# A change to a kernel

A Trainium2 kernel in raw Bass. Each change is traced through the code before it is run; then its result is given, and at the end why.

## The inputs

From the reference program:

~~~python
kernel_name = 'mk_sandwich_d2_jaxref_r8_0ad864'
~~~

The reference program's inputs, by name, type and shape:

~~~text
L0_attn_hidden_states: float32 [4, 256, 512]
L0_attn_Wq: float32 [512, 512]
L0_attn_Wkv: float32 [512, 32]
L0_attn_Wo: float32 [512, 512]
L0_ffn_W: float32 [512, 512]
L0_ffn_bias: float32 [512]
L0_ffn_A: float32 [16, 16, 512]
L0_ffn_Bf: float32 [16, 512, 16]
L0_ffn_coeffs: float32 [16]
L0_ffn_scales: float32 [16]
L1_attn_Wq: float32 [4096, 512]
L1_attn_Wk: float32 [1024, 512]
L1_attn_Wv: float32 [1024, 512]
L1_attn_Wo: float32 [512, 4096]
L1_ffn_W_gate: float32 [1376, 512]
L1_ffn_W_up: float32 [1376, 512]
L1_ffn_W_down: float32 [512, 1376]
~~~

## The kernel

This version passes the check below. Parts that the changes do not touch are left out, as marked.

~~~python
from contextlib import ExitStack
import numpy as np
import concourse.bass as bass
from concourse import mybir
F32 = mybir.dt.float32
F32R = mybir.dt.float32r
F16 = mybir.dt.float16
BF16 = mybir.dt.bfloat16
ALU = mybir.AluOpType
ACT = mybir.ActivationFunctionType
P = 128
NB, TB = 4, 256
BT = TB // P
NT = NB * BT
D = 512
KD = D // P
# ... lines 17 to 23 left out
NEXP, RANK = 16, 16
ER = NEXP * RANK // P
NG, HG, HD1 = 8, 4, 128
SC1 = HD1 ** -0.5
QW = HG * HD1
GW = QW + 2 * HD1
F = 1376
FT = (F + P - 1) // P
# ... lines 32 to 35 left out
def rope_tables():
# ... lines 37 to 45 left out
    cos, sin = np.cos(freqs), np.sin(freqs)
    return (np.concatenate([cos, cos]).astype(np.float32),
            np.concatenate([-sin, sin]).astype(np.float32))
def constants():
    q, c = np.arange(P)[:, None], np.arange(2 * P)[None, :]
    hidden = np.where(c - P > q, np.float32(MASKED), np.float32(0))
    cos, sin = rope_tables()
# ... lines 53 to 60 left out
    engine.nop(nofuse=True)
class Norm:
# ... lines 63 to 84 left out
    def inverse(self, pool, b, minus_half):
        pool.wait_ge(self.var_ready, b + 1)
        pool.tensor_tensor(self.rstd[:, :], self.var_eps[:, :], minus_half, ALU.pow)\
            .then_inc(self.rstd_ready, 1)
# ... lines 89 to 93 left out
def split_product(pe, out, left, right, first, last):
    (lh, ll), (rh, rl) = left, right
    pe.matmul(out, lh, rh, start=first, stop=False)
    pe.matmul(out, lh, rl, start=False, stop=False)
    return pe.matmul(out, ll, rh, start=False, stop=last)
def layer0(nc, dram, keep, X, ps, consts):
    ident, minus_half, consts_in = consts["ident"], consts["minus_half"], consts["in"]
    ctx = ExitStack()
    sb = lambda name, shape, dt: ctx.enter_context(nc.sbuf_tensor(name, shape, dt))
    sem = lambda name: nc.semaphore(name).__enter__()
    pair = lambda name, shape: [sb(f"{name}_{x}", shape, F32R) for x in ("hi", "lo")]
# ... lines 105 to 107 left out
    ln1, ln2, ln3, ln4 = (Norm(f"ln{n}", keep, sem) for n in (1, 2, 3, 4))
    def weight(name, shape):
        hi = sb(f"{name}_hi", shape, F32R)
# ... lines 111 to 116 left out
    a_raw = sb("a_raw", [P, ER, D], F32)
    bf_raw = sb("bf_raw", [P, ER, D], F32)
    wq_raw, wq = weight("wq0", [P, KD, D])
    wkv_raw, wkv = weight("wkv0", [P, KD, P + HD0])
    gate_w = sb("gate_w", [P, 2, ER], F32)
    gate_p = sb("gate_p", [P, ER], F32)
# ... lines 123 to 141 left out
    probT = [sb(f"probT0_{x}", [P, 4, SW], F16) for x in ("hi", "lo")]
    x_in = [sem(f"x_in{b}") for b in range(NB)]
    wq_in, kv_in, wo_in, wf_in, small_in = (sem(n) for n in ("wq_in", "kv_in", "wo_in", "wf_in", "small_in"))
    wq_hi, wq_lo, wkv_hi, wkv_lo = (sem(n) for n in ("wq_hi", "wq_lo", "wkv_hi", "wkv_lo"))
    wo_hi, wo_lo, wf_hi, wf_lo = (sem(n) for n in ("wo_hi", "wo_lo", "wf_hi", "wf_lo"))
    gate_done, bf_scaled, adapters_done, w_eff_done = (sem(n) for n in ("gate_done", "bf_scaled", "adapters_done", "w_eff_done"))
# ... lines 148 to 156 left out
    ffn_done, biased, x2_done = (sem(n) for n in ("ffn_done0", "biased0", "x2_done0"))
# ... lines 158 to 160 left out
    AT = {"out": LAG_V - 1, "oT": LAG_V + 1, "oT_out": LAG_V + 2, "wo": LAG_V + 3, "n2": LAG_V + 7, "a2": 12, "x1": 13, "n3": 14,
# ... lines 162 to 169 stand in the diff
        return ps[bank][:, :].rearrange("p (k n) -> p k n", k=KD)
    def xrow(b, t):
        return X[:, b * BT + t, :]
    def sync(sp):
        tiled = lambda name: dram[name].rearrange("(k p) n -> p k n", p=P)
# ... lines 175 to 184 left out
    def sync_consts(act):
        act.dma_start(distance[:, :], dram["distance"]).then_inc(small_in, 16)
        act.dma_start(slot_rows[:, :], dram["slot_rows"]).then_inc(small_in, 16)
        act.dma_start(gate_w[:, :, :], dram["gate_w"]).then_inc(small_in, 16)
        act.dma_start(bias_b[:, :], dram["bias0"].partition_broadcast(P)).then_inc(small_in, 16)
    def split_in_place(pl, raw, parts, hi_done, lo_done):
        pl.tensor_scalar(parts[0][:, :, :], raw[:, :, :], 1.0, 1.0, ALU.mult, ALU.mult).then_inc(hi_done, 1)
        pl.wait_ge(hi_done, 1)
# ... lines 193 to 200 stand in the diff
        split_v(pl, 0)
        copy_v(pl, 0)
        ln1.inverse(pl, 1, minus_half[:, 0:BT])
        pl.wait_ge(wo_in, 16)
# ... lines 205 to 238 left out
    def scalar(act):
# ... lines 240 to 245 left out
        act_kv(act, 0)
# ... lines 247 to 253 stand in the diff
        act_batch(act, NB - 1, True, False)
        for step in range(LAG_V):
# ... lines 256 to 268 left out
    def act_qT(act, b, j):
        n = 2 * j
        act.wait_ge(qT_done, b * QG + n + 1)
        if past(b, 1):
            act.wait_ge(s_done, (b - 1) * H0 + 4 * n + 4)
        act.activation(qT[:, 2 * n:2 * n + 2, :], ps[6][:, :].rearrange("p (k n) -> p k n", k=2), ACT.Copy)\
           .then_inc(qT_act, 1)
# ... lines 276 to 297 left out
    def act_batch(act, b, tail, prologue):
        for step in range(H0):
# ... lines 300 to 306 left out
            if prologue and step == AT["kv_out"]:
                act_kv(act, b + 1)
            if prologue and step == AT["q0_out"]:
                act_q(act, b + 1, 0)
# ... lines 311 to 318 stand in the diff
        dve.tensor_tensor(lo, source, hi.bitcast(F32), ALU.subtract).then_inc(done, 1)
    def lo_in_place(dve, raw, parts, hi_done, lo_done):
        lo_part(dve, parts[0][:, :, :], parts[1][:, :, :], raw[:, :, :], hi_done, 1, lo_done)
    def vector(dve):
        dve.wait_ge(x_in[0], 16)
# ... lines 324 to 343 stand in the diff
        with dve.Fori(1, NB - 1) as b:
            dve_batch(dve, b, True, True)
        dve_batch(dve, NB - 1, True, False)
        for step in range(LAG_V):
# ... lines 348 to 356 left out
    def dve_xT(dve, b):
        for t in range(BT):
            lo_part(dve, xT[0][:, :, t * P:(t + 1) * P], xT[1][:, :, t * P:(t + 1) * P], turned(6 + t),
                    xT_hi, b * BT + t + 1, xT_lo)
# ... lines 361 to 383 left out
    def dve_qT(dve, b, j):
        n = 2 * j + 1
        dve.wait_ge(qT_done, b * QG + n + 1)
        if past(b, 1):
            dve.wait_ge(s_done, (b - 1) * H0 + 4 * n + 4)
        dve.tensor_copy(qT[:, 2 * n:2 * n + 2, :], ps[7][:, :].rearrange("p (k n) -> p k n", k=2)).then_inc(qT_dve, 1)
# ... lines 390 to 441 left out
    def dve_bias(dve, b, t):
        dve.wait_ge(ffn_done, b * BT + t + 1)
        dve.tensor_tensor(delta[:, t, :], ps[6 + t][:, :], bias_b[:, :], ALU.add).then_inc(biased, 1)
    def dve_n4(dve, b):
        dve.wait_ge(biased, b * BT + BT)
        ln4.moments(dve, b, lambda t: delta[:, t, :], True)
    def dve_a4(dve, b):
# ... lines 449 to 454 stand in the diff
    def dve_batch(dve, b, tail, prologue):
        for step in range(H0):
# ... lines 457 to 464 stand in the diff
            dve_probT(dve, b, step)
            if step == 1 and tail:
# ... lines 467 to 474 stand in the diff
                dve_fT(dve, b - 1, oT_hi, oT_lo)
# ... lines 476 to 508 left out
    def tensor(pe):
# ... lines 510 to 515 left out
        pe.wait_ge(wq_lo, 1)
# ... lines 517 to 524 stand in the diff
        pe_batch(pe, NB - 1, True, False)
        for step in range(LAG_V):
# ... lines 527 to 568 left out
    def pe_qT(pe, b, j):
        if j == 0:
            pe.wait_ge(q_lo, b * BT + BT)
        else:
            pe.wait_ge(qT_act, b * (QG // 2) + j)
            pe.wait_ge(qT_dve, b * (QG // 2) + j)
        for n in (2 * j, 2 * j + 1):
            for c in range(4):
                two, t = 2 * n + c // 2, c % 2
                last = pe.transpose(ps[6 + n % 2][:, c * P:(c + 1) * P],
                                    q_slots[:, t, 2 * two:2 * two + 2, :, :].rearrange("p h s d -> p (h s d)").bitcast(F32),
                                    ident[:, :])
            last.then_inc(qT_done, 1)
    def pe_head(pe, b, step, v_too=False):
# ... lines 583 to 611 left out
        if under_way(b, step, LAG_V):
# ... lines 613 to 618 left out
            for qb, kb, c in ((0, 0, 0), (1, 0, P), (1, 1, 2 * P)):
                for part in range(2):
                    for n in range(3):
# ... lines 622 to 638 stand in the diff
            if last:
                pe.wait_ge(biased, b * BT)
# ... lines 641 to 653 left out
    def pe_x1T(pe, b, shared):
# ... lines 655 to 658 left out
            transpose_tok(pe, tok, t, x1T_done)
# ... lines 660 to 667 stand in the diff
                pe.wait_ge(wo_lo, 1)
                pe_linear(pe, b - 1, wo, oT_lo, wo_done, step - AT["wo"])
            if prologue and step == AT["xT"]:
# ... lines 671 to 675 left out
            if tail and 0 <= step - AT["ffn"] < CHUNKS:
                pe.wait_ge(wf_lo, 1)
                if prologue and step == AT["ffn"] + 2:
# ... lines 679 to 681 left out
            for t in range(BT):
# ... lines 683 to 690 stand in the diff
    def all_chunks(weights, ready, done):
# ... lines 692 to 698 left out
    tail = {"pool_n2": inverse(ln2), "pool_n3": inverse(ln3), "pool_n4": inverse(ln4),
            "act_x1T": lambda act: act_turned(act, last, x1T_done, x1T_hi),
            "dve_n2": lambda dve: dve_n2(dve, last), "dve_a2": lambda dve: dve_a2(dve, last),
            "dve_x1": lambda dve: dve_x1(dve, last), "dve_n3": lambda dve: dve_n3(dve, last),
            "dve_a3": lambda dve: dve_a3(dve, last), "dve_x1T": lambda dve: dve_fT(dve, last, x1T_hi, x1T_lo),
            "dve_bias": bias, "dve_n4": lambda dve: dve_n4(dve, last), "dve_a4": lambda dve: dve_a4(dve, last),
# ... lines 705 to 711 left out
def past(count, n):
    return not isinstance(count, int) or count >= n
# ... lines 714 to 717 left out
class BatchNorm:
# ... lines 719 to 739 left out
    def inverse(self, pool, use, minus_half):
        pool.wait_ge(self.var_ready, use + 1)
        pool.tensor_tensor(self.rstd[:, use % 2, :], self.var_eps[:, use % 2, :], minus_half[:, 0:BT], ALU.pow)\
            .then_inc(self.rstd_ready, 1)
    def apply(self, dve, use, source, target):
        n = use % 2
        dve.wait_ge(self.rstd_ready, use + 1)
        for t in range(BT):
            dve.tensor_scalar(target(t), source(t), self.mv[:, n, t, 0:1], self.rstd[:, n, t:t + 1],
                              ALU.subtract, ALU.mult).then_inc(self.normed, 1)
class Stream:
    def __init__(self, sb, sem, X, XT, acc, ps, ident, minus_half, x2_done):
        self.x2_done = x2_done
        self.X, self.XT, self.acc, self.ps, self.ident, self.minus_half = X, XT, acc, ps, ident, minus_half
        self.post = BatchNorm("post", sb, sem)
# ... lines 755 to 760 stand in the diff
    def rows(self, what, b):
        return lambda t: what[:, b * BT + t, :]
    def post_moments(self, dve, rnd, b):
        self.post.moments(dve, rnd * NB + b, self.rows(self.acc, b))
    def post_apply(self, dve, rnd, b):
        self.post.apply(dve, rnd * NB + b, self.rows(self.acc, b), self.rows(self.acc, b))
    def add(self, engine, rnd, b):
        X, acc = self.X, self.acc
# ... lines 769 to 775 stand in the diff
        else:
            dve.wait_ge(self.x2_done, b * BT + BT)
        self.pre.moments(dve, rnd * NB + b, self.rows(self.X, b))
    def pre_apply(self, dve, rnd, b):
        self.pre.apply(dve, rnd * NB + b, self.rows(self.X, b), lambda t: self.tok[:, b % 2 * BT + t, :])
    def turn(self, pe, rnd, n, bank):
        pe.wait_ge(self.pre.normed, rnd * NT + n + 1)
        for k in range(KD):
            last = pe.transpose(self.ps[bank][:, k * P:(k + 1) * P], self.tok[:, n % (2 * BT), k * P:(k + 1) * P],
                                self.ident[:, :])
        last.then_inc(self.turned, 1)
    def turned_tile(self, bank):
        return self.ps[bank][:, :].rearrange("p (k n) -> p k n", k=KD)
    def hi(self, act, rnd, n, bank):
        act.wait_ge(self.turned, rnd * NT + n + 1)
        act.activation(self.XT[0][:, :, n * P:(n + 1) * P], self.turned_tile(bank), ACT.Copy).then_inc(self.hi_out, 1)
    def lo(self, dve, rnd, n, bank):
        dve.wait_ge(self.hi_out, rnd * NT + n + 1)
        dve.tensor_tensor(self.XT[1][:, :, n * P:(n + 1) * P], self.turned_tile(bank),
                          self.XT[0][:, :, n * P:(n + 1) * P].bitcast(F32), ALU.subtract).then_inc(self.lo_out, 1)
def layer1_attention(nc, dram, keep, stream, XT, acc, ps, consts, tail, room):
# ... lines 797 to 799 left out
    sem = lambda name: nc.semaphore(name).__enter__()
    pair = lambda name, shape: [sb(f"{name}_{x}", shape, F32R) for x in ("hi", "lo")]
    prob, pT, oT, wo = keep["prob"], keep["pT"], keep["oT"], keep["wo"]
    w_raw = sb("w_raw1", [P, KD, GW], F32)
    w = pair("w1", [P, KD, GW])
    wo_raw = sb("wo_raw1", [P, HG, D], F32)
    cos, sin = sb("cos1", [P, TB], F32), sb("sin1", [P, TB], F32)
# ... lines 807 to 810 left out
    k_sum, k_rot = sb("k_sum1", [P, TB], F32), sb("k_rot1", [P, TB], F32)
    q_sum, q_rot = sb("q_sum1", [P, 2, TB], F32), sb("q_rot1", [P, 2, TB], F32)
    vT = sb("vT1", [P, TB], F32)
# ... lines 814 to 820 stand in the diff
    kv_done, vT_out, v_turned, v_hi, v_lo = (sem(n) for n in ("kv_done1", "vT_out1", "v_turned1", "v_hi1", "v_lo1"))
# ... lines 822 to 827 stand in the diff
    def heads(bank):
        return ps[bank][:, :].rearrange("p (h n) -> p h n", h=2)
    def over_pair(table):
        return table[:, :].rearrange("p (a n) -> p a n", a=1).to_broadcast([P, 2, TB])
    def over_groups(engine, step):
        for b in range(NB):
            step(0, b, b > 0, True)
        with engine.Fori(1, NG - 1) as g:
            for b in range(NB):
                step(g, b, True, True)
        for b in range(NB):
# ... lines 839 to 853 stand in the diff
        if past(u, 1):
            pe.wait_ge(v_lo, u)
        xs = slice(b * TB, (b + 1) * TB)
        for c0, o in ((KC, 0), (VC, TB)):
            for n in range(KD):
# ... lines 859 to 874 stand in the diff
    def turn_v(pe, u, b):
        pe.wait_ge(vT_out, u + 1)
        pe.wait_ge(k_cos, u + 1)
        for t in range(BT):
            last = pe.transpose(ps[BM[0]][:, t * P:(t + 1) * P], vT[:, t * P:(t + 1) * P], ident[:, :])
# ... lines 880 to 919 left out
    def more(g):
        return not (isinstance(g, int) and g == NG - 1)
# ... lines 922 to 944 stand in the diff
            scores(pe, u, b, 1)
            if before:
                prob_v(pe, u - 1, pb, 1)
# ... lines 948 to 954 stand in the diff
            scores(pe, u, b, 3)
            if after:
                if nb == 0:
                    pe.wait_ge(qw_lo, g * 2 + 3)
# ... lines 959 to 976 left out
            done, rnd = finishing(g, b)
# ... lines 978 to 988 left out
    def wait_q_left(pe, u, after, t):
        pe.wait_ge(q_cos, u * 2 + 3 + t if after else u * 2 + 1 + t)
# ... lines 991 to 1001 stand in the diff
    def act_wo(act, g):
        act.wait_ge(wo_in, g * 16 + 16)
# ... lines 1004 to 1006 left out
    def swap_halves(act, target, source, done):
        act.activation(target[0:half], source[half:HD1], ACT.Copy).then_inc(done, 1)
        act.activation(target[half:HD1], source[0:half], ACT.Copy).then_inc(done, 1)
    def act_kv(act, u, b):
# ... lines 1011 to 1014 left out
        act.activation(vT[:, :], ps[BM[0]][:, TB:2 * TB], ACT.Copy).then_inc(vT_out, 1)
# ... lines 1016 to 1019 left out
    def act_q(act, u, b, p):
# ... lines 1021 to 1027 stand in the diff
    def act_v_hi(act, u, b):
        act.wait_ge(v_turned, u + 1)
        act.activation(v[b % 2][0][:, :, :], ps[BM[0]][:, 0:TB].rearrange("p (t n) -> p t n", t=BT), ACT.Copy).then_inc(v_hi, 1)
# ... lines 1031 to 1037 left out
    def act_pT(act, u, b, h):
        act.wait_ge(pT_done, u * HG + h + 1)
        act.activation(pT[0][:, h, :], ps[BP[h % 2]][:, 0:SW], ACT.Copy).then_inc(pT_hi, 1)
    def act_o(act, u, b, p):
# ... lines 1042 to 1053 stand in the diff
        act_q_hi(act, 0, 0, 0)
        act_q(act, 0, 0, 1)
# ... lines 1056 to 1059 left out
        def step(g, b, before, after):
            u, nb, pb = g * NB + b, (b + 1) % NB, (b - 1) % NB
            if b == 3 and more(g):
                act_qw(act, g + 1, 1)
            act_exp(act, u, b, 0)
            act_exp(act, u, b, 1)
            if before:
                act_o(act, u - 1, pb, 1)
            if after:
                act_kv(act, u + 1, nb)
            act_exp(act, u, b, 2)
            act_exp(act, u, b, 3)
            if after:
                act_k_hi(act, u + 1, nb)
                if b == 2 and more(g):
                    act_kvw(act, g + 1)
                act_q(act, u + 1, nb, 0)
            act_pT(act, u, b, 0)
            act_pT(act, u, b, 1)
            if after:
                act_q_hi(act, u + 1, nb, 0)
                act_q(act, u + 1, nb, 1)
                act_q_hi(act, u + 1, nb, 1)
                act_v_hi(act, u + 1, nb)
            act_pT(act, u, b, 2)
            act_pT(act, u, b, 3)
            done, rnd = finishing(g, b)
            if done is not None:
                stream.hi(act, rnd, done * BT, BM[0])
            act_o(act, u, b, 0)
            if done is not None:
                stream.hi(act, rnd, done * BT + 1, BM[0])
            if b == 0 and past(g, 1):
                act_wo(act, g)
            if b == 2 and more(g):
                act_qw(act, g + 1, 0)
        over_groups(act, step)
        act_o(act, U - 1, NB - 1, 1)
    def dve_kvw(dve, g):
        dve.wait_ge(kvw_hi, g + 1)
        dve.tensor_tensor(w[1][:, :, 0:QC], w_raw[:, :, 0:QC], w[0][:, :, 0:QC].bitcast(F32), ALU.subtract).then_inc(kvw_lo, 1)
# ... lines 1101 to 1105 left out
    def dve_k_add(dve, u, b):
        dve.wait_ge(k_sin, u + 1)
        dve.wait_ge(k_cos, u + 1)
        dve.tensor_tensor(k_sum[:, :], k_sum[:, :], k_rot[:, :], ALU.add).then_inc(k_added, 1)
    def dve_k_lo(dve, u, b):
        dve.wait_ge(k_hi, u + 1)
        dve.tensor_tensor(k[b % 2][1][:, :], k_sum[:, :], k[b % 2][0][:, :].bitcast(F32), ALU.subtract).then_inc(k_lo, 1)
    def dve_q_cos(dve, u, b, p):
# ... lines 1114 to 1120 stand in the diff
        dve.tensor_tensor(q_sum[:, :, :], q_sum[:, :, :], q_rot[:, :, :], ALU.add).then_inc(q_added, 1)
    def dve_q_lo(dve, u, b, p):
        dve.wait_ge(q_hi, u * 2 + p + 1)
        dve.tensor_tensor(q[b % 2][1][:, 2 * p:2 * p + 2, :], q_sum[:, :, :],
# ... lines 1125 to 1143 left out
    def dve_pT(dve, u, b, h):
        dve.wait_ge(pT_hi, u * HG + h + 1)
        dve.tensor_tensor(pT[1][:, h, :], ps[BP[h % 2]][:, 0:SW], pT[0][:, h, :].bitcast(F32), ALU.subtract).then_inc(pT_lo, 1)
    def dve_o(dve, u, b, p):
        dve.wait_ge(o_hi, u * 2 + p + 1)
        dve.tensor_tensor(oT[1][:, 2 * p:2 * p + 2, :], heads(BO), oT[0][:, 2 * p:2 * p + 2, :].bitcast(F32),
                          ALU.subtract).then_inc(o_lo, 1)
# ... lines 1151 to 1156 stand in the diff
        stream.post_moments(dve, 0, b)
    def vector(dve):
        for b in range(2):
# ... lines 1160 to 1183 stand in the diff
        for p in range(2):
# ... lines 1185 to 1190 stand in the diff
            done, rnd = finishing(g, b)
            if rnd == 0:
                tail["dve_n4"](dve)
            if rnd == 1:
# ... lines 1195 to 1278 left out
    def pool(pl, next_weights):
        stream.pre.inverse(pl, 0, stream.minus_half)
        stream.pre.inverse(pl, 1, stream.minus_half)
# ... lines 1282 to 1294 stand in the diff
            if b == 3 and more(g):
                pool_qw(pl, g + 1, 1)
            if rnd == 0:
                tail["pool_n4"](pl)
            if rnd == 1:
                stream.post.inverse(pl, done, stream.minus_half)
            if after:
                pool_k(pl, u + 1, nb)
            pool_norm(pl, u, b, 0)
            if after:
                pool_q(pl, u + 1, nb, 0)
            pool_norm(pl, u, b, 1)
            if done is not None:
                stream.pre.inverse(pl, rnd * NB + done, stream.minus_half)
            if after:
                pool_q(pl, u + 1, nb, 1)
            if b == 0:
                pool_wo(pl, g)
            if b == 2 and more(g):
                pool_qw(pl, g + 1, 0)
# ... lines 1315 to 1322 left out
def swiglu(nc, dram, stream, XT, acc, ps, room):
    ctx = ExitStack()
    sb = lambda name, shape, dt: ctx.enter_context(nc.sbuf_tensor(name, shape, dt))
    sem = lambda name: nc.semaphore(name).__enter__()
    GU, W = KD * 2 * P, KD * 2 * P + D
    C = 2
    TC = NT // C * P
    raw = [sb(f"ffn_raw{n}", [P, W], F32) for n in range(2)]
    w = [[sb(f"ffn_w{n}_{x}", [P, W], F32R) for x in ("hi", "lo")] for n in range(2)]
    act_gate = sb("act_gate", [P, C, TC], F32)
    h32 = sb("h32", [P, C, TC], F32)
    h = [[sb(f"h{n}_{x}", [P, C, TC], F32R) for x in ("hi", "lo")] for n in range(2)]
    raw_in = [sem(f"ffn_raw_in{n}") for n in range(2)]
    gu_hi, gu_lo, dw_hi, dw_lo = (sem(n) for n in ("gu_hi", "gu_lo", "dw_hi", "dw_lo"))
    gate_done, up_done, gate_out, h_done, h_hi, h_lo = (sem("ffn_" + n) for n in ("gate_done", "up_done", "gate_out", "h_done", "h_hi", "h_lo"))
    down_done, down_added = sem("down_done"), sem("down_added")
# ... lines 1339 to 1347 stand in the diff
            sp.dma_start(raw[f][:, :], dram["ffn_w"][f]).then_inc(raw_in[f], 16)
        with sp.Fori(1, (FT - 1) // 2) as i:
            for n in range(2):
                sp.wait_ge(dw_lo, 2 * i + n - 1)
                sp.dma_start(raw[n][:, :], dram["ffn_w"][2 * i + n]).then_inc(raw_in[n], 16)
        sp.wait_ge(dw_lo, FT - 2)
        sp.dma_start(raw[(FT - 1) % 2][:, :], dram["ffn_w"][FT - 1]).then_inc(raw_in[(FT - 1) % 2], 16)
    def tensor(pe):
        def step(f, n):
            pe.wait_ge(gu_lo, f + 1)
            for c in range(C):
                if isinstance(f, int) and f == 0:
                    if c == 1:
                        for t in range(NT // C, NT):
                            stream.turn(pe, 1, t, t)
                    pe.wait_ge(stream.lo_out, NT + (c + 1) * (NT // C))
                for up, done in ((0, gate_done), (1, up_done)):
                    if past(f, 1):
                        pe.wait_ge(h_done, (f - 1) * C + c + 1)
                    for k in range(KD):
                        cols = slice(k * 2 * P + up * P, k * 2 * P + up * P + P)
                        xs = slice(c * TC, (c + 1) * TC)
# ... lines 1370 to 1390 stand in the diff
                act.wait_ge(gate_done, f * C + c + 1)
                if past(f, 1):
                    act.wait_ge(h_done, (f - 1) * C + c + 1)
                act.activation(act_gate[:, c, :], ps[2 * c][:, :], ACT.Silu).then_inc(gate_out, 1)
                if c == 0 and isinstance(f, int) and f == 0:
                    for t in range(NT // C, NT):
                        stream.hi(act, 1, t, t)
            for c in range(C):
                act.wait_ge(h_done, f * C + c + 1)
                act.activation(h[n][0][:, c, :], h32[:, c, :], ACT.Copy).then_inc(h_hi, 1)
        over_tiles(act, step)
    def vector(dve):
        def step(f, n):
            for c in range(C):
                dve.wait_ge(gate_out, f * C + c + 1)
                dve.wait_ge(up_done, f * C + c + 1)
                if past(f, 1):
                    dve.wait_ge(h_lo, (f - 1) * C + c + 1)
                dve.tensor_tensor(h32[:, c, :], ps[2 * c + 1][:, :], act_gate[:, c, :], ALU.mult).then_inc(h_done, 1)
# ... lines 1410 to 1416 stand in the diff
                dve.wait_ge(down_done, f * NT + t + 1)
                if past(f, 1):
                    dve.wait_ge(down_added, (f - 1) * NT + t + 1)
# ... lines 1420 to 1435 stand in the diff
        stand_apart(pl)
        pl.tensor_scalar(w[n][0][:, cols], raw[n][:, cols], 1.0, 1.0, ALU.mult, ALU.mult).then_inc(hi, 1)
        pl.wait_ge(hi, f + 1)
        pl.tensor_tensor(w[n][1][:, cols], raw[n][:, cols], w[n][0][:, cols].bitcast(F32), ALU.subtract).then_inc(lo, 1)
# ... lines 1440 to 1446 left out
    def pool(pl):
        def step(f, n, ahead=True):
            for c in range(C):
                pl.wait_ge(h_hi, f * C + c + 1)
                pl.tensor_tensor(h[n][1][:, c, :], h32[:, c, :], h[n][0][:, c, :].bitcast(F32), ALU.subtract).then_inc(h_lo, 1)
            if ahead:
                split_down(pl, f + 1, 1 - n)
                split_gate_up(pl, f + 2, n)
# ... lines 1455 to 1458 left out
        with pl.Fori(1, (FT - 3) // 2) as i:
            step(2 * i, 0)
            step(2 * i + 1, 1)
        step(FT - 3, (FT - 3) % 2)
# ... lines 1463 to 1471 stand in the diff
    return {"sync": sync, "first_weights": first_weights, "pool": pool, "scalar": scalar, "vector": vector,
            "tensor": tensor}
def host_layout(inp):
# ... lines 1475 to 1495 left out
    down = np.pad(np.asarray(inp["L1_ffn_W_down"]).T, pad).reshape(FT, P, D)
    a["ffn_w"] = c(np.concatenate([np.concatenate([gate, up], 3).reshape(FT, P, KD * 2 * P), down], 2))
    return a
def build(nc, dram, out):
    with ExitStack() as ctx:
        sb = lambda name, shape, dt: ctx.enter_context(nc.sbuf_tensor(name, shape, dt))
        sem = lambda name: nc.semaphore(name).__enter__()
        X = sb("X", [P, NT, D], F32)
        ident = sb("ident_sb", [P, P], F32)
        minus_half = sb("minus_half", [P, NT], F32)
        ps = [ctx.enter_context(nc.psum_tensor(f"bank{i}", [P, 512], F32)) for i in range(8)]
# ... lines 1507 to 1509 left out
        split = lambda name, shape: [sb(f"{name}_{x}", shape, F32R) for x in ("hi", "lo")]
        early = {"pT": split("pT1", [P, HG, SW]), "oT": split("oT1", [P, HG, TB]), "wo": split("wo1", [P, HG, D]),
                 "prob": sb("prob1", [P, HG, SW], F32)}
        XT = [sb(f"XT_{x}", [P, KD, NB * TB], F32R) for x in ("hi", "lo")]
        acc = sb("acc", [P, NT, D], F32)
        stream = Stream(sb, sem, X, XT, acc, ps, ident, minus_half, l0["x2_done"])
# ... lines 1516 to 1519 left out
        def _(sp):
            sp.dma_start(ident[:, :], dram["ident"]).then_inc(ident_in, 16)
            l0["sync"](sp)
            attention["sync"](sp)
# ... lines 1524 to 1530 stand in the diff
        def _(pl):
            pl.memset(minus_half[:, :], -0.5).then_inc(half_set, 1)
# ... lines 1533 to 1551 left out
def kernel(**inputs):
# ... lines 1553 to 1556 left out
    dram = {name: nc.dram_tensor(f"in_{name}_dram", a.shape, mybir.dt.from_np(a.dtype), kind="ExternalInput").ap()
# ... lines 1558 to 1562 left out
~~~

## The check

Each version is built for the chip and then run in the instruction-level simulator with its race detector on. The run must end, and the outputs must be finite and agree with the reference within bounds. A version can fail by a data race, a semaphore race, a deadlock, NaN or inf, wrong values, a read of memory that it has not written, or a refusal by the build. The simulator fills memory that was never written with NaN and refuses most reads of bytes that still belong to an earlier tile.

## Change 1, to the kernel above

~~~diff
--- before.py
+++ after.py
@@ -162,8 +162,9 @@
           "a3": 15, "x1T": 16, "x1T_out": 17, "ffn": 20, "bias": (22, 24), "n4": 24, "a4": 25, "x2": 27,
           "n1": 7, "a1": 8, "xT": 14, "xT_out": 15, "kv": 18, "kv_out": 20, "v": 21, "q0": 24, "q0_out": 26, "q1": 26, "q1_out": 28,
           "qT": (29, 30, 31, 0), "qT_out": (30, 31, 0, 1)}
+    FIRST_QT, FIRST_QT_OUT = (None, 0, 1, 2), (None, 1, 2, 3)
     CHUNKS = 4
-    MERGE = (6, 8, 10, 12)
+    MERGE = (5, 7, 9, 11)
     def q_bank(t):
         return ps[6 + t][:, :].rearrange("p (h a d) -> p h a d", h=H0, a=1).to_broadcast([P, H0, 2, HD0])
     def turned(bank):
@@ -193,8 +194,8 @@
         pl.tensor_tensor(parts[1][:, :, :], raw[:, :, :], parts[0][:, :, :].bitcast(F32), ALU.subtract)\
           .then_inc(lo_done, 1)
     def pool(pl):
+        ln1.inverse(pl, 0, minus_half[:, 0:BT])
         pl.wait_ge(small_in, 64)
-        ln1.inverse(pl, 0, minus_half[:, 0:BT])
         for h in range(H0):
             pl.tensor_scalar(alibi[:, h, :], distance[:, :], float(slopes[h]) / SC0, 1.0, ALU.mult, ALU.mult)\
               .then_inc(alibi_done, 1)
@@ -247,7 +248,6 @@
         act_q(act, 0, 0)
         act_q(act, 0, 1)
         act_qT(act, 0, 0)
-        act_qT(act, 0, 1)
         act_batch(act, 0, False, True)
         with act.Fori(1, NB - 1) as b:
             act_batch(act, b, True, True)
@@ -311,8 +311,10 @@
             if prologue and step == AT["q1_out"]:
                 act_q(act, b + 1, 1)
             for j, at in enumerate(AT["qT_out"]):
-                if step == at and (j >= 2 or prologue):
+                if step == at and (j < 2 and prologue or j >= 2 and tail):
                     act_qT(act, b if j >= 2 else b + 1, j)
+                if not tail and step == FIRST_QT_OUT[j]:
+                    act_qT(act, 0, j)
             act_exp(act, b, step)
     def lo_part(dve, hi, lo, source, ready, count, done):
         dve.wait_ge(ready, count)
@@ -324,20 +326,14 @@
         ln1.moments(dve, 0, lambda t: xrow(0, t))
         lo_in_place(dve, wkv_raw, wkv, wkv_hi, wkv_lo)
         ln1.apply(dve, 0, lambda t: xrow(0, t), lambda t: x_tok[:, t, :])
+        dve_xT(dve, 0)
         lo_in_place(dve, wq_raw, wq, wq_hi, wq_lo)
-        dve_xT(dve, 0)
         dve.wait_ge(small_in, 64)
         dve_k(dve, 0)
         dve_v(dve, 0, 0)
         dve_q(dve, 0, 0)
         dve_q(dve, 0, 1)
         dve_qT(dve, 0, 0)
-        dve_qT(dve, 0, 1)
-        dve.wait_ge(wf_in, 48)
-        dve.tensor_tensor(gate_p[:, :], gate_w[:, 0, :], gate_w[:, 1, :], ALU.mult).then_inc(gate_done, 1)
-        dve.wait_ge(gate_done, 1)
-        for r in range(ER):
-            dve.tensor_scalar(bf_raw[:, r, :], bf_raw[:, r, :], gate_p[:, r:r + 1], None, ALU.mult).then_inc(bf_scaled, 1)
         for b in range(1, NB):
             dve.wait_ge(x_in[b], 16)
         dve_batch(dve, 0, False, True)
@@ -449,6 +445,12 @@
         ln4.apply(dve, b, lambda t: delta[:, t, :], lambda t: delta[:, t, :])
     def dve_x2(dve, b):
         add_delta(dve, b, ln4, x2_done)
+    def dve_gates(dve):
+        dve.wait_ge(wf_in, 48)
+        dve.tensor_tensor(gate_p[:, :], gate_w[:, 0, :], gate_w[:, 1, :], ALU.mult).then_inc(gate_done, 1)
+        dve.wait_ge(gate_done, 1)
+        for r in range(ER):
+            dve.tensor_scalar(bf_raw[:, r, :], bf_raw[:, r, :], gate_p[:, r:r + 1], None, ALU.mult).then_inc(bf_scaled, 1)
     def dve_merge(dve, k):
         dve.wait_ge(adapters_done, k + 1)
         dve.tensor_tensor(wf_raw[:, k, :], ps[6 + k % 2][:, :], wf_raw[:, k, :], ALU.add).then_inc(w_eff_done, 1)
@@ -457,8 +459,10 @@
             if step == 0:
                 dve_kT(dve, b)
             for j, at in enumerate(AT["qT_out"]):
-                if step == at and (j >= 2 or prologue):
+                if step == at and (j < 2 and prologue or j >= 2 and tail):
                     dve_qT(dve, b if j >= 2 else b + 1, j)
+                if not tail and step == FIRST_QT_OUT[j]:
+                    dve_qT(dve, 0, j)
             if prologue and step == AT["v"]:
                 dve_v(dve, b + 1, step % 2, b * H0 + step + 1)
             dve_mask(dve, b, step)
@@ -467,8 +471,10 @@
                 dve_inverse(dve, b - 1, 1)
             if step == H0 // 2 + 1:
                 dve_inverse(dve, b, 0)
-            if not tail and step - 1 in MERGE:
-                dve_merge(dve, MERGE.index(step - 1))
+            if not tail and step == 4:
+                dve_gates(dve)
+            if not tail and step - ER in MERGE:
+                dve_merge(dve, MERGE.index(step - ER))
             if tail and step == AT["out"]:
                 dve_out(dve, b - 1)
             if tail and step == AT["oT_out"]:
@@ -517,8 +523,7 @@
         for t in range(BT):
             for half in range(2):
                 pe_q(pe, 0, t, half)
-        for j in range(3):
-            pe_qT(pe, 0, j)
+        pe_qT(pe, 0, 0)
         pe_batch(pe, 0, False, True)
         with pe.Fori(1, NB - 1) as b:
             pe_batch(pe, b, True, True)
@@ -622,17 +627,17 @@
                         last = pe.matmul(ps[4 + qb][:, cols], probT[part][:, h % 4, c:c + P], v_parts[:, n, kb, :],
                                          start=(kb == 0 and part == 0 and n == 0), stop=(kb == qb and part == 1 and n == 2))
             last.then_inc(pv_done, 1)
-    def pe_merge(pe, k):
+    def pe_merge(pe, k, r):
         pe.wait_ge(bf_scaled, ER)
         if k < 2:
             pe.wait_ge(qT_act, QG // 2)
             pe.wait_ge(qT_dve, QG // 2)
         else:
             pe.wait_ge(w_eff_done, k - 1)
-        for r in range(ER):
-            last = pe.matmul(ps[6 + k % 2][:, :], a_raw[:, r, k * P:(k + 1) * P], bf_raw[:, r, :],
-                             start=(r == 0), stop=(r == ER - 1))
-        last.then_inc(adapters_done, 1)
+        last = pe.matmul(ps[6 + k % 2][:, :], a_raw[:, r, k * P:(k + 1) * P], bf_raw[:, r, :],
+                         start=(r == 0), stop=(r == ER - 1))
+        if r == ER - 1:
+            last.then_inc(adapters_done, 1)
     def pe_oT(pe, b, last):
         for t in range(BT):
             pe.wait_ge(o_out, b * BT + t + 1)
@@ -660,8 +665,9 @@
     def pe_batch(pe, b, tail, prologue):
         for step in range(H0):
             pe_head(pe, b, step, prologue and step == AT["v"])
-            if not tail and step in MERGE:
-                pe_merge(pe, MERGE.index(step))
+            for r in range(ER):
+                if not tail and step - r in MERGE:
+                    pe_merge(pe, MERGE.index(step - r), r)
             if tail and step == AT["oT"]:
                 pe_oT(pe, b - 1, False)
             if tail and 0 <= step - AT["wo"] < CHUNKS:
@@ -683,8 +689,10 @@
                 if prologue and 0 <= step - AT[f"q{t}"] < 2:
                     pe_q(pe, b + 1, t, step - AT[f"q{t}"])
             for j, at in enumerate(AT["qT"]):
-                if step == at and (j == 3 or prologue):
+                if step == at and (j < 3 and prologue or j == 3 and tail):
                     pe_qT(pe, b if j == 3 else b + 1, j)
+                if not tail and step == FIRST_QT[j]:
+                    pe_qT(pe, 0, j)
     last = NB - 1
     def inverse(norm):
         return lambda pl: norm.inverse(pl, last, minus_half[:, 0:BT])
@@ -755,6 +763,7 @@
         self.pre = BatchNorm("pre", sb, sem)
         self.tok = sb("turn_tok", [P, 2 * BT, D], F32)
         self.summed = sem("summed")
+        self.last_summed = sem("last_summed")
         self.turned = sem("turned")
         self.hi_out = sem("turn_hi_out")
         self.lo_out = sem("turn_lo_out")
@@ -769,7 +778,8 @@
         for t in range(BT):
             n = b * BT + t
             engine.wait_ge(self.post.normed, rnd * NT + n + 1)
-            engine.tensor_tensor(X[:, n, :], X[:, n, :], acc[:, n, :], ALU.add).then_inc(self.summed, 1)
+            done = self.last_summed if rnd == 1 and b == NB - 1 else self.summed
+            engine.tensor_tensor(X[:, n, :], X[:, n, :], acc[:, n, :], ALU.add).then_inc(done, 1)
     def pre_moments(self, dve, rnd, b):
         if rnd:
             dve.wait_ge(self.summed, b * BT + BT)
@@ -814,7 +824,8 @@
     q = [pair(f"q1_{n}", [P, HG, TB]) for n in range(2)]
     k = [pair(f"k1_{n}", [P, TB]) for n in range(2)]
     v = [pair(f"v1_{n}", [P, BT, HD1]) for n in range(2)]
-    acc_zero, tables_in, w_in, wo_in = sem("acc_zero"), sem("tables_in"), sem("w_in1"), sem("wo_in1")
+    acc_zero, tables_in = sem("acc_zero"), sem("tables_in")
+    kvw_in, qw_in, wo_in = sem("kvw_in1"), sem("qw_in1"), sem("wo_in1")
     kvw_hi, qw_hi, kvw_lo, qw_lo, wo_hi, wo_lo = (sem(n) for n in ("kvw_hi", "qw_hi", "kvw_lo", "qw_lo", "wo_hi1", "wo_lo1"))
     s_done, masked, exp_done, inv_done, normed = (sem(n) for n in ("s_done1", "masked1", "exp_done1", "inv_done1", "normed1"))
     pT_done, pT_hi, pT_lo = (sem(n) for n in ("pT_done1", "pT_hi1", "pT_lo1"))
@@ -822,6 +833,7 @@
     k_halves, k_sin, k_cos, k_added, k_hi, k_lo = (sem(n) for n in ("k_halves", "k_sin", "k_cos", "k_added", "k_hi1", "k_lo1"))
     q_done, q_halves, q_sin, q_cos, q_added, q_hi, q_lo = (sem(n) for n in ("q_done1", "q_halves", "q_sin", "q_cos", "q_added", "q_hi1", "q_lo1"))
     pv_done, o_hi, o_lo, wo_done, added = (sem(n) for n in ("pv_done1", "o_hi1", "o_lo1", "wo_done1", "added1"))
+    FIRST_BANKS = (0, 1, 2, 3, 4, 0)
     BS, BP, BO, BM = (0, 1), (2, 3), 4, (5, 6, 7)
     KC, VC, QC = 0, HD1, 2 * HD1
     half = HD1 // 2
@@ -839,15 +851,17 @@
             step(NG - 1, b, True, b < NB - 1)
     def sync(sp):
         sp.wait_ge(*room)
+        sp.dma_start(w_raw[:, :, 0:QC], dram["w1"][0][:, :, 0:QC]).then_inc(kvw_in, 16)
         sp.dma_start(cos[:, :], dram["cos"]).then_inc(tables_in, 16)
         sp.dma_start(sin[:, :], dram["sin"]).then_inc(tables_in, 16)
+        sp.dma_start(w_raw[:, :, QC:GW], dram["w1"][0][:, :, QC:GW]).then_inc(qw_in, 16)
         sp.dma_start(causal[:, :], dram["causal"]).then_inc(tables_in, 16)
-        sp.dma_start(w_raw[:, :, :], dram["w1"][0]).then_inc(w_in, 16)
         sp.dma_start(wo_raw[:, :, :], dram["wo1"][0]).then_inc(wo_in, 16)
         with sp.Fori(1, NG) as g:
             sp.wait_ge(qw_lo, g * 2)
             sp.wait_ge(kvw_lo, g)
-            sp.dma_start(w_raw[:, :, :], dram["w1"][g]).then_inc(w_in, 16)
+            sp.dma_start(w_raw[:, :, 0:QC], dram["w1"][g][:, :, 0:QC]).then_inc(kvw_in, 16)
+            sp.dma_start(w_raw[:, :, QC:GW], dram["w1"][g][:, :, QC:GW]).then_inc(qw_in, 16)
             sp.wait_ge(wo_lo, g)
             sp.dma_start(wo_raw[:, :, :], dram["wo1"][g]).then_inc(wo_in, 16)
     def project_kv(pe, u, b):
@@ -859,16 +873,20 @@
                 last = split_product(pe, ps[BM[0]][:, o:o + TB], (w[0][:, n, c0:c0 + HD1], w[1][:, n, c0:c0 + HD1]),
                                      (XT[0][:, n, xs], XT[1][:, n, xs]), n == 0, n == KD - 1)
         last.then_inc(kv_done, 1)
+    def q_bank(u, p):
+        return BP[p] if isinstance(u, int) and u == 0 else BM[1 + p]
     def project_q(pe, u, b, p):
         if past(u, 3):
             pe.wait_ge(added, (u - 3) * 2 + p + 1)
-        elif u:
+        elif u == 2:
             pe.wait_ge(q_cos, (u - 1) * 2 + p + 1)
+        elif u == 1:
+            pe.wait_ge(tail["biased"], NT - 1 + p)
         xs = slice(b * TB, (b + 1) * TB)
         for h in (2 * p, 2 * p + 1):
             c0 = QC + h * HD1
             for n in range(KD):
-                last = split_product(pe, ps[BM[1 + p]][:, (h % 2) * TB:(h % 2 + 1) * TB],
+                last = split_product(pe, ps[q_bank(u, p)][:, (h % 2) * TB:(h % 2 + 1) * TB],
                                      (w[0][:, n, c0:c0 + HD1], w[1][:, n, c0:c0 + HD1]),
                                      (XT[0][:, n, xs], XT[1][:, n, xs]), n == 0, n == KD - 1)
         last.then_inc(q_done, 1)
@@ -922,23 +940,26 @@
     def finishing(g, b):
         if isinstance(g, int) and g == NG - 1 and b >= 2:
             return b - 2, 1
-        if isinstance(g, int) and g == 0 and b == 0:
+        if isinstance(g, int) and g == 0 and b == 1:
             return NB - 1, 0
         return None, None
     def tensor(pe):
         tail["pe_wo"](pe)
-        for t in range(NT - BT):
-            stream.turn(pe, 0, t, t)
-        tail["pe_x1T"](pe)
-        pe.wait_ge(stream.lo_out, NT - BT)
+        for t in range(2 * BT):
+            stream.turn(pe, 0, t, FIRST_BANKS[t])
+        pe.wait_ge(stream.lo_out, BT)
         pe.wait_ge(kvw_lo, 1)
         project_kv(pe, 0, 0)
+        tail["pe_x1T"](pe)
+        for t in range(2 * BT, NT - BT):
+            stream.turn(pe, 0, t, FIRST_BANKS[t])
+        pe.wait_ge(qw_lo, 2)
+        pe.wait_ge(stream.lo_out, 2 * BT)
+        project_q(pe, 0, 0, 0)
+        project_q(pe, 0, 0, 1)
         tail["pe_ffn"](pe)
-        pe.wait_ge(qw_lo, 2)
-        for p in range(2):
-            pe.wait_ge(tail["biased"], NT - 1 + p)
-            project_q(pe, 0, 0, p)
         turn_v(pe, 0, 0)
+        pe.wait_ge(stream.lo_out, NT - BT)
         def step(g, b, before, after):
             u, nb, pb = g * NB + b, (b + 1) % NB, (b - 1) % NB
             scores(pe, u, b, 0)
@@ -948,7 +969,7 @@
             if after:
                 if nb == 0:
                     pe.wait_ge(kvw_lo, g + 2)
-                if isinstance(g, int) and g == 0 and b == 1:
+                if isinstance(g, int) and g == 0 and b == 2:
                     pe.wait_ge(stream.lo_out, NT)
                 project_kv(pe, u + 1, nb)
             scores(pe, u, b, 2)
@@ -991,11 +1012,13 @@
     def q_columns(p):
         return slice(QC + p * (QW // 2), QC + (p + 1) * (QW // 2))
     def act_kvw(act, g):
-        act.wait_ge(w_in, g * 16 + 16)
+        act.wait_ge(kvw_in, g * 16 + 16)
         if past(g, 1):
             act.wait_ge(kv_done, g * NB)
         act.activation(w[0][:, :, 0:QC], w_raw[:, :, 0:QC], ACT.Copy).then_inc(kvw_hi, 1)
     def act_qw(act, g, p):
+        if p == 0:
+            act.wait_ge(qw_in, g * 16 + 16)
         if past(g, 1):
             act.wait_ge(q_done, g * (2 * NB) - 1 + p)
         act.activation(w[0][:, :, q_columns(p)], w_raw[:, :, q_columns(p)], ACT.Copy).then_inc(qw_hi, 1)
@@ -1021,7 +1044,7 @@
         act.wait_ge(q_done, u * 2 + p + 1)
         if (p or past(u, 1)):
             act.wait_ge(q_added, u * 2 + p)
-        swap_halves(act, q_rot, heads(BM[1 + p]), q_halves)
+        swap_halves(act, q_rot, heads(q_bank(u, p)), q_halves)
     def act_q_hi(act, u, b, p):
         act.wait_ge(q_added, u * 2 + p + 1)
         act.activation(q[b % 2][0][:, 2 * p:2 * p + 2, :], q_sum[:, :, :], ACT.Copy).then_inc(q_hi, 1)
@@ -1042,12 +1065,14 @@
         act.wait_ge(pv_done, u * 2 + p + 1)
         act.activation(oT[0][:, 2 * p:2 * p + 2, :], heads(BO), ACT.Copy).then_inc(o_hi, 1)
     def scalar(act):
-        for t in range(NT - BT):
-            stream.hi(act, 0, t, t)
         act_kvw(act, 0)
+        for t in range(2 * BT):
+            stream.hi(act, 0, t, FIRST_BANKS[t])
         act_qw(act, 0, 0)
         act_qw(act, 0, 1)
         tail["act_x1T"](act)
+        for t in range(2 * BT, NT - BT):
+            stream.hi(act, 0, t, FIRST_BANKS[t])
         act_kv(act, 0, 0)
         act_k_hi(act, 0, 0)
         act_q(act, 0, 0, 0)
@@ -1114,7 +1139,7 @@
         dve.wait_ge(q_halves, u * 4 + 2 * p + 2)
         if (p or past(u, 1)):
             dve.wait_ge(q_lo, u * 2 + p)
-        dve.tensor_tensor(q_sum[:, :, :], heads(BM[1 + p]), over_pair(cos), ALU.mult).then_inc(q_cos, 1)
+        dve.tensor_tensor(q_sum[:, :, :], heads(q_bank(u, p)), over_pair(cos), ALU.mult).then_inc(q_cos, 1)
     def dve_q_add(dve, u, b, p):
         dve.wait_ge(q_sin, u * 2 + p + 1)
         dve.wait_ge(q_cos, u * 2 + p + 1)
@@ -1151,6 +1176,8 @@
     def dve_add(dve, u, b, t):
         dve.wait_ge(wo_done, u * 2 + t + 1)
         row = acc[:, b * BT + t, :]
+        if isinstance(u, int) and u == 0:
+            dve.wait_ge(acc_zero, 1)
         dve.tensor_tensor(row, row, ps[BM[1 + t]][:, :], ALU.add).then_inc(added, 1)
     def finish_moments(dve, b):
         dve.wait_ge(added, ((NG - 1) * NB + b + 1) * 2)
@@ -1160,24 +1187,22 @@
             stream.pre_moments(dve, 0, b)
         for b in range(2):
             stream.pre_apply(dve, 0, b)
+        dve_kvw(dve, 0)
         tail["dve_n2"](dve)
-        stream.pre_moments(dve, 0, 2)
+        for t in range(BT):
+            stream.lo(dve, 0, t, FIRST_BANKS[t])
         tail["dve_a2"](dve)
         tail["dve_x1"](dve)
+        stream.pre_moments(dve, 0, 2)
         tail["dve_n3"](dve)
-        for t in range(BT):
-            stream.lo(dve, 0, t, t)
+        for t in range(BT, 2 * BT):
+            stream.lo(dve, 0, t, FIRST_BANKS[t])
         stream.pre_apply(dve, 0, 2)
         tail["dve_a3"](dve)
-        for t in range(BT, 2 * BT):
-            stream.lo(dve, 0, t, t)
-        dve_kvw(dve, 0)
+        tail["dve_x1T"](dve)
         for t in range(2 * BT, NT - BT):
-            stream.lo(dve, 0, t, t)
-        tail["dve_x1T"](dve)
+            stream.lo(dve, 0, t, FIRST_BANKS[t])
         dve.wait_ge(tables_in, 48)
-        dve.wait_ge(acc_zero, 1)
-        tail["dve_bias"](dve)
         dve_k_cos(dve, 0, 0)
         dve_k_add(dve, 0, 0)
         dve_k_lo(dve, 0, 0)
@@ -1185,6 +1210,7 @@
             dve_q_cos(dve, 0, 0, p)
             dve_q_add(dve, 0, 0, p)
             dve_q_lo(dve, 0, 0, p)
+        tail["dve_bias"](dve)
         dve_v_lo(dve, 0, 0)
         def step(g, b, before, after):
             u, nb, pb = g * NB + b, (b + 1) % NB, (b - 1) % NB
@@ -1282,13 +1308,13 @@
         tail["pool_n2"](pl)
         stream.pre.inverse(pl, 2, stream.minus_half)
         tail["pool_n3"](pl)
-        pl.memset(acc[:, :, :], 0.0).then_inc(acc_zero, 1)
         pl.wait_ge(tables_in, 48)
         pool_qw(pl, 0, 0)
         pool_qw(pl, 0, 1)
         pool_k(pl, 0, 0)
         pool_q(pl, 0, 0, 0)
         pool_q(pl, 0, 0, 1)
+        pl.memset(acc[:, :, :], 0.0).then_inc(acc_zero, 1)
         def step(g, b, before, after):
             u, nb, pb = g * NB + b, (b + 1) % NB, (b - 1) % NB
             done, rnd = finishing(g, b)
@@ -1339,9 +1365,13 @@
     def over_tiles(engine, step):
         for f in range(3):
             step(f, f % 2)
-        with engine.Fori(1, (FT - 1) // 2) as i:
+        with engine.Fori(1, (FT - 3) // 2) as i:
             step(2 * i + 1, 1)
             step(2 * i + 2, 0)
+        for f in (FT - 2, FT - 1):
+            step(f, f % 2)
+    def ends(f):
+        return isinstance(f, int) and f == FT - 1
     def sync(sp):
         sp.wait_ge(*room)
         for f in range(2):
@@ -1370,21 +1400,24 @@
                         last = split_product(pe, ps[2 * c + up][:, :], (w[n][0][:, cols], w[n][1][:, cols]),
                                              (XT[0][:, k, xs], XT[1][:, k, xs]), k == 0, k == KD - 1)
                     last.then_inc(done, 1)
-            if past(f, 1):
-                down(f - 1, 1 - n)
-        def down(f, n):
-            pe.wait_ge(dw_lo, f + 1)
+            if past(f, 1) and not ends(f):
+                down((f - 1,), f - 1, 1 - n)
+        def down(tiles, f, n):
             for t in range(NT):
                 c, ts = t // (NT // C), slice(t % (NT // C) * P, (t % (NT // C) + 1) * P)
-                if t % (NT // C) == 0:
-                    pe.wait_ge(h_lo, f * C + c + 1)
                 if t >= 4 or past(f, 1):
                     pe.wait_ge(down_added, f * NT + t - 3)
-                last = split_product(pe, ps[4 + t % 4][:, :], (h[n][0][:, c, ts], h[n][1][:, c, ts]),
-                                     (w[n][0][:, GU:W], w[n][1][:, GU:W]), True, True)
+                for number, tile in enumerate(tiles):
+                    if t == 0:
+                        pe.wait_ge(dw_lo, tile + 1)
+                    if t % (NT // C) == 0:
+                        pe.wait_ge(h_lo, tile * C + c + 1)
+                    m = (n + number) % 2
+                    last = split_product(pe, ps[4 + t % 4][:, :], (h[m][0][:, c, ts], h[m][1][:, c, ts]),
+                                         (w[m][0][:, GU:W], w[m][1][:, GU:W]), number == 0, number == len(tiles) - 1)
                 last.then_inc(down_done, 1)
         over_tiles(pe, step)
-        down(FT - 1, (FT - 1) % 2)
+        down((FT - 2, FT - 1), FT - 2, (FT - 2) % 2)
     def scalar(act):
         def step(f, n):
             for c in range(C):
@@ -1410,7 +1443,7 @@
                 if c == 0 and isinstance(f, int) and f == 0:
                     for t in range(NT // C, NT):
                         stream.lo(dve, 1, t, t)
-            if past(f, 1):
+            if past(f, 1) and not ends(f):
                 add(f - 1)
         def add(f):
             for t in range(NT):
@@ -1420,16 +1453,17 @@
                     dve.tensor_tensor(acc[:, t, :], acc[:, t, :], ps[4 + t % 4][:, :], ALU.add).then_inc(down_added, 1)
                 else:
                     dve.tensor_copy(acc[:, t, :], ps[4 + t % 4][:, :]).then_inc(down_added, 1)
-                if isinstance(f, int) and f == FT - 1 and t % BT == BT - 1:
+                if isinstance(f, int) and f == FT - 2 and t % BT == BT - 1:
                     dve.wait_ge(down_added, f * NT + t + 1)
                     b = t // BT
                     stream.post_moments(dve, 1, b)
                     if b:
                         stream.post_apply(dve, 1, b - 1)
-            if isinstance(f, int) and f == FT - 1:
+            if isinstance(f, int) and f == FT - 2:
                 stream.post_apply(dve, 1, NB - 1)
+                stream.add(dve, 1, NB - 1)
         over_tiles(dve, step)
-        add(FT - 1)
+        add(FT - 2)
     def split(pl, f, n, cols, hi, lo, used, count):
         if past(f, 2):
             pl.wait_ge(used, (f - 1) * count)
@@ -1463,9 +1497,8 @@
         step(FT - 2, (FT - 2) % 2, False)
         split_down(pl, FT - 1, (FT - 1) % 2)
         step(FT - 1, (FT - 1) % 2, False)
-        for b in range(NB + 1):
-            if b < NB:
-                stream.post.inverse(pl, NB + b, stream.minus_half)
+        for b in range(NB):
+            stream.post.inverse(pl, NB + b, stream.minus_half)
             if b:
                 stream.add(pl, 1, b - 1)
     ctx.close()
@@ -1524,7 +1557,10 @@
             ffn["sync"](sp)
             rows = out.rearrange("(n p) d -> p n d", p=P)
             for t in range(NT):
-                sp.wait_ge(stream.summed, NT + t + 1)
+                if t < NT - BT:
+                    sp.wait_ge(stream.summed, NT + t + 1)
+                else:
+                    sp.wait_ge(stream.last_summed, t - (NT - BT) + 1)
                 sp.dma_start(rows[:, t, :], X[:, t, :]).then_inc(out_done, 16)
             sp.wait_ge(out_done, NT * 16)
         @block.gpsimd
~~~

### Trace

1. Hunks in order.
- Layer 0: `FIRST_QT`/`FIRST_QT_OUT` are added and `MERGE` moves to (5,7,9,11). Pool's `ln1.inverse(0)` precedes the `small_in` wait.
- The batch-0 query transposes (banks 6, 7; `qT_done`, `qT_act`, `qT_dve`) move into the batch.
- `dve_xT` precedes the `wq` split. The gates become `dve_gates` at step 4. `pe_merge` does one `r` per step.
- Stream: `last_summed` takes the last round-1 batch.
- Attention: `w_in` splits into `kvw_in` and `qw_in`. `FIRST_BANKS` and `q_bank` pick new banks, `finishing` moves to b == 1, and the preludes are reordered. The `acc` memset and `acc_zero` wait move.
- SwiGLU: tiles 9 and 10 share one down accumulation. DVE adds the last batch, and SP waits on `last_summed` for t = 6, 7.

2. Batch-0 qT. PE does j=0 before the batch, then j=1,2,3 at steps 0,1,2. ACT and DVE drain j=0 before, then j=1,2,3 at steps 1,2,3. Does PE at step 0 wait for a later drain? `pe.wait_ge(qT_act, b * (QG // 2) + j)` asks 1, met by the prologue drain. At step 1 it asks 2, met by the drain at ACT/DVE step 1, which needs PE's step-0 transposes. Step 2 asks 3. No cycle. j=1 supplies heads 8 to 15, later than its step-1 drain.

3. Doubling or omission of qT? With `tail` false, j=3 on PE and j=2,3 on ACT/DVE are skipped by the old table and issued by the new one. With `tail` true the table works as before. Batch 0's steps 29 to 31 issue j=0..2 for batch 1. Each batch gives 4 drains per engine, so the counts stay `b * 4`.

4. Merge. ER = 16*16/128 = 2. PE: step 5 k0 r0, step 6 k0 r1, steps 7, 8 k1 in bank 7, steps 9, 10 k2, steps 11, 12 k3. DVE drains at steps 7, 9, 11, 13. k2 waits `w_eff_done` 1, from DVE step 7; k3 waits 2, from step 9. For k<2 the wait for four drains covers j=3, read at step 3. Heads run between r0 and r1. `first_mm` clears only the bank it writes, and the printed head code writes bank `4 + qb`, so the open group in bank 6 or 7 keeps its bits.

5. Gates. DVE step 4 waits `wf_in` 48, having already waited `small_in` 64 for `gate_w`. PE's first need is `bf_scaled` 2 at step 5. DVE step 4 needs heads issued by then, so there is no cycle. `a_raw` is covered by the same `wf_in` wait through `bf_scaled`.

6. Pool's early `ln1.inverse` reads `minus_half`, written by Pool's memset `half_set`. `small_in` never ordered that memset; the lines around it are left out. `var_eps` is covered by `var_ready`. DVE's earlier `dve_xT` needs only the ACT copies counted by `xT_hi`.

7. Weight DMAs. `kvw_in` and `qw_in` each gain 16 per group. `act_kvw` waits `g*16+16`; `act_qw` waits at p=0, and p=1 follows on the same engine. DVE and Pool read `w_raw` only behind `kvw_hi` and `qw_hi`. SP reloads after `qw_lo >= 2g` and `kvw_lo >= g`, so only one load per semaphore is outstanding. `tables_in` still totals 48. `room` is not printed; no verdict can rest on it.

8. Attention prelude, PE: turns 0..3 go into banks 0..3, then `lo_out` 2, `kvw_lo` 1, and kv into bank 5. Next are x1T, turn 4 in bank 4 and turn 5 in bank 0. Is bank 0 free? `lo_out >= 2` was waited, and `lo` of tile 0 follows its `hi`. Then `lo_out` 4 frees banks 2 and 3 before `project_q(0)`.

9. Does the prelude cycle? ACT: kvw, hi 0..3, qw, x1T, hi 4, 5, kv. DVE: kvw, n2, lo 0, 1, a2, x1, moments 2, n3, lo 2, 3, apply 2, a3, x1T, lo 4, 5. PE's x1T waits for a3, which needs turns 0..3, hi 0..3 and Pool's inverses, but not turns 4, 5. Pool's order n2, pre 2, n3 matches DVE's. ACT's hi 4, 5 follow PE's x1T. No cycle.

10. `tok` slots: apply 2 overwrites slots 0, 1 after DVE's lo of tiles 0, 1, so PE has finished reading. Apply 3, in step 1, reuses slots 2, 3, long after lo 2, 3.

11. First q in banks 2, 3, then pT in the same banks: can a transpose meet an unread q? PE issues scores 2 and 3 before the pT work, and those heads read the p=1 low part, produced after `q_cos` 2, which waits `q_halves`. The scores' own wait is left out, but its data need stands. Scores use banks 0, 1 and PV bank 4; `pe.wait_ge(stream.lo_out, NT - BT)` closes both.

12. `project_q(1)` is the first q in banks 6, 7. `biased` 7+p means DVE has read last FFN bank 6+p. Its `dve_bias` comes after q_lo; `pe_ffn` needs x1T only, so it ends. u=2 waits `q_cos` 3+p; u=3 waits `added` 1+p. Register u is always at least 4 and takes `past`.

13. `finishing` at (0,1): tiles 6, 7 are turned in step 1. Their first reader is `project_kv(3, nb=3)` at b=2, guarded by `lo_out` NT there. ACT, Pool and DVE share `finishing`. PE's bank-5 wait around the turn is left out.

14. `acc`: Pool zeroes it after `pool_q`. The first touch is `dve_add` at u=0, which now waits `acc_zero`. Later rows are touched by DVE after that wait in its own order.

15. SwiGLU: FT = 11. Tiles 0..2, register 3..8, then 9, 10. Step 9 runs down of 8 on h[0]; step 10 runs none; the final call uses m=1 for tile 9 and m=0 for 10. Is h[0] overwritten early? Tile 10's `h_hi` follows its up matmuls, behind down 8 on PE, whose matmuls complete in order.
 - Waits at t=0: `dw_lo` 10 and 11, `h_lo` 19 and 21. t=4: `h_lo` 20 and 22.
 - Bank 4 reuse: `down_added` 69 is tile 8's t=4 drain. `down_done` reaches 80, and DVE waits 73..80.
 - Pool's `split_down(10)` asks a use count of 9 tiles; the wrapper is left out, and 72 is reached in step 9.
 - The start flag is only on tile 9 and stop only on tile 10: one group per row tile `t`.

16. Final sums. Pool adds batches 0..2: `summed` reaches 8+6 = 14, and SP's largest wait is 14. DVE adds batch 3 after `normed` 15, 16 and raises `last_summed` to 1, 2, which SP asks. Pool's `inverse(NB+3)` comes after add 1, whose normalised rows DVE has produced by then. One engine raises each counter there, so no mixed increments.

17. Lifetimes: q buffers can now be written before the last layer-0 FFN and bias are over. Whether they overlap `wf`, x1T or `bias_b` depends on allocation lines left out. The weight DMAs already landed before that FFN.

18. Weighing: no fault follows from the printed lines. The riskiest new access is turn 5 and the first q in reused banks 0, 2 and 3, closed by `pe.wait_ge(stream.lo_out, BT)` and `pe.wait_ge(stream.lo_out, 2 * BT)`. The remaining doubt is the unprinted `room` and the allocation. The forecast is that the version passes.

Verdict before the run: it passes the check (chance of passing: 77 in 100).

### Result

The version passed the check.

## Why change 1 passed

A near version failed with a semaphore race:

~~~text
SemaphoreRace: SP (I-136) waits for semaphore $194 summed >= 13, which can be met by Pool (I-786) (incremented it to 13) and also by DVE (I-5330) (incremented it to 15), DVE (I-5332) (incremented it to 16): on hardware the wait may pass after either.
~~~

From that version to this one:

~~~diff
--- before.py
+++ after.py
@@ -764,4 +764,5 @@
         self.tok = sb("turn_tok", [P, 2 * BT, D], F32)
         self.summed = sem("summed")
+        self.last_summed = sem("last_summed")
         self.turned = sem("turned")
         self.hi_out = sem("turn_hi_out")
@@ -778,5 +779,6 @@
             n = b * BT + t
             engine.wait_ge(self.post.normed, rnd * NT + n + 1)
-            engine.tensor_tensor(X[:, n, :], X[:, n, :], acc[:, n, :], ALU.add).then_inc(self.summed, 1)
+            done = self.last_summed if rnd == 1 and b == NB - 1 else self.summed
+            engine.tensor_tensor(X[:, n, :], X[:, n, :], acc[:, n, :], ALU.add).then_inc(done, 1)
     def pre_moments(self, dve, rnd, b):
         if rnd:
@@ -1556,5 +1558,8 @@
             rows = out.rearrange("(n p) d -> p n d", p=P)
             for t in range(NT):
-                sp.wait_ge(stream.summed, NT + t + 1)
+                if t < NT - BT:
+                    sp.wait_ge(stream.summed, NT + t + 1)
+                else:
+                    sp.wait_ge(stream.last_summed, t - (NT - BT) + 1)
                 sp.dma_start(rows[:, t, :], X[:, t, :]).then_inc(out_done, 16)
             sp.wait_ge(out_done, NT * 16)
~~~

The fragile place is the output counter. In round 1 Pool adds batches 0 to 2 and DVE adds batch 3, while SP sends each row of `X` on a count. `done = self.last_summed if rnd == 1 and b == NB - 1 else self.summed` keeps the engines apart: Pool carries `summed` from 8 to 14, DVE carries `last_summed` to 2. SP waits for 9 to 14 on the first and for 1 and 2 on the second.

The near version put all eight increments on `summed`. Pool issues `stream.post.inverse(pl, NB + b, ...)` for b = 3 before `stream.add(pl, 1, 2)`. DVE's batch-3 apply and add need that inverse, but nothing makes them wait for Pool's last two adds. With `summed` at 12, a DVE increment could therefore make it 13 while row 4 is not yet summed, and SP would send an old row. The message names this wait: `summed >= 13`, met by Pool (I-786) or by DVE (I-5330, I-5332). The 15 and 16 are only the order of that run; the early order was not run.

The deciding rule comes from the message: a wait must not be satisfiable by one engine's increments and also by another's, when nothing orders the two. The code shows that this order is missing: no wait of DVE's batch-3 apply and add covers Pool's adds for batch 2.

The trace in hindsight. The forecast was right. Step 16 decided it: `summed` ends at 8+6 = 14, `last_summed` takes 1 and 2, and "no mixed increments" is the property that the near version lacked. It did not work out why sharing would race, and step 18 ranked the reused banks as riskier. Steps 6, 7, 10, 11, 13, 15 and 17 lean partly on left-out lines. The pass settles for the checker the doubts about `room`, the allocation, `minus_half` and the order of scores before pT; it settles nothing about a chip.

To carry over. When part of a counted job moves to a second engine, check for each wait whether that engine's increments can arrive before the first engine's remaining ones; if nothing orders them, a partial count on a shared semaphore does not say which rows are ready.
